# A change to a kernel

A Trainium2 kernel in Tile for eight cores. Each change is traced through the code before it is run; then its result is given, and at the end why.

## The inputs

From the reference program:

~~~python
kernel_name = 'mk_prb_d1_jaxref_r8_28bbe6'
~~~

The reference program's inputs, by name, type and shape, before any split over the cores:

~~~text
L0_attn_x: bfloat16 [4, 512, 256]
L0_attn_wq: bfloat16 [256, 256]
L0_attn_wk: bfloat16 [256, 256]
L0_attn_wv: bfloat16 [256, 256]
L0_attn_wo: bfloat16 [256, 256]
L0_ffn_gate_w: bfloat16 [64, 256]
L0_ffn_w_gate: bfloat16 [64, 256, 176]
L0_ffn_w_up: bfloat16 [64, 256, 176]
L0_ffn_w_down: bfloat16 [64, 176, 256]
L0_ffn_sw_gate: bfloat16 [256, 352]
L0_ffn_sw_up: bfloat16 [256, 352]
L0_ffn_sw_down: bfloat16 [352, 256]
~~~

## The kernel

This version passes the check below. Parts that the changes do not touch are left out, as marked.

~~~python
from contextlib import ExitStack
import numpy as np
import ml_dtypes
from concourse import mybir, bass
from concourse.libnrt import PhysicalAddress, get_dma_mask_from_physical, logical_to_physical_core_id
DT = mybir.dt
BF = DT.bfloat16
F32 = DT.float32
OP = mybir.AluOpType
ACT = mybir.ActivationFunctionType
GROUPS = [list(range(8))]
def input_shard_spec():
# ... lines 13 to 22 left out
def _consts():
    p = np.arange(128)
    idperm = np.zeros((128, 2, 8, 16), np.float32)
# ... lines 26 to 30 left out
    hsum = (p[:, None] // 32 == np.arange(64)[None, :] // 16).astype(np.float32)
    ca = np.concatenate([idperm.reshape(128, 256), dup, hsum], axis=1)
    inv = 10000.0 ** (-2.0 * np.arange(8, dtype=np.float64) / 16)
    d = p % 16
    ver = (p // 16) % 2
    ang = np.arange(512)[None, :].astype(np.float64) * inv[d // 2][:, None]
    sgn = np.where(d % 2 == 0, -1.0, 1.0)[:, None]
    kt = np.where(ver[:, None] == 0, np.cos(ang), np.sin(ang) * sgn)
    L = np.zeros((128, 4, 4, 32), np.float32)
    M = np.zeros((128, 2, 32, 4), np.float32)
# ... lines 41 to 48 left out
    mi = (1.0 - cs * cs).astype(np.float32).reshape(128, 1).view(bf)
    cl = np.concatenate([L.reshape(128, 512).astype(bf), M.reshape(128, 256).astype(bf), mi], axis=1)
    return ca.astype(bf), kt.astype(bf), cl
class Plan:
    def __init__(self, banks):
        self.tasks, self.names, self.banks, self.events = [], {}, banks, {}
        self.idle = None
    def event(self, name, at):
        self.events[name] = at
    def add(self, name, eng, dur, fn, deps=(), alloc=None, free=(), after=0.0):
# ... lines 59 to 63 left out
    def emit(self, order, engines):
        left = set(self.names)
        for item in order:
# ... lines 67 to 70 left out
            name, _, eng = name.partition("@")
            t = self.names[name]
            left.remove(name)
            if len(t["engs"]) > 1:
                t["fn"](engines[eng])
            else:
# ... lines 77 to 92 stand in the diff
    V, S, G, T, P_ = nc.vector, nc.scalar, nc.gpsimd, nc.tensor, nc.sync
    ca_np, kt_np, cl_np = _consts()
    ca_d = nc.inline_tensor(ca_np, name="cac")
# ... lines 96 to 99 left out
    with ExitStack() as es:
        K = es.enter_context(tc.sbuf_pool(name="const", bufs=1))
        W = es.enter_context(tc.sbuf_pool(name="work", bufs=2))
        banks = {n: es.enter_context(tc.psum_pool(name="bank_" + n, bufs=1)) for n in "abcdew"}
        def sb(shape, dt, name):
            return K.tile(shape, dt, name=name)
        def pm(shape, dt=F32):
            return banks[plan.slot].tile(shape, dt, name="bank_" + plan.slot)
# ... lines 108 to 113 left out
        xn_own = sb([128, 2, 256], BF, "xn_own")
        xn_all = sb([128, 8, 512], BF, "xn_all")
        y_tx = [sb([128, 256], BF, f"y_tx{j}") for j in range(2)]
# ... lines 117 to 125 left out
        sems = list(cc.sems)
        es.enter_context(tc.manual_schedule())
        def allgather(dst, src, sem):
            inc = cc.remote_dma_broadcast_einops(dst, src, remote_sem=sem, repeat="R p f -> S p R f")
            trig = cc.last_trigger
            cc.wait_inc(sem, inc, acquire=[dst])
            return trig
        def alltoall(dst, src, sem):
            inc = cc.remote_dma_broadcast_einops(dst[:], src[:], remote_sem=sem, rearrange="R P S F -> S P R F")
            trig = cc.last_trigger
            cc.wait_inc(sem, inc, acquire=[dst[:]])
            return trig
        ca = sb([128, 448], BF, "cat")
        xo = sb([128, 2, 256], BF, "xo")
        xp = sb([128, 2, 256], BF, "xp")
        gw = sb([64, 256], BF, "gw")
        kt = sb([128, 512], BF, "ktt")
        cl = sb([128, 770], BF, "clt")
        wraw = {n: sb([128, 256], BF, n + "_raw") for n in ("wk", "wq", "wv")}
# ... lines 145 to 149 left out
        swd = sb([128, 3, 256], BF, "swd")
        idperm = ca[:, 0:256]
        dup = ca[:, 256:384]
        hsum = ca[:, 384:448]
        Lc = cl[:, 0:512].rearrange("p (u s) -> p u s", u=4)
        emask = cl[:, 512:768]
        mi = cl[:, 768:770].bitcast(F32)
        def load_gu(j, w_i, n):
            return P_.dma_start(out=wgu[j][:, w_i],
                                in_=ins["L0_ffn_w_" + n][4 * j:4 * j + 4].rearrange("e (p k) i -> p e k i", k=2))
# ... lines 160 to 165 stand in the diff
        G.memset(warm[:], 0.0)
        hs = P_.partition_id() % 2
        hv = V.partition_id() % 2
        xv = x.rearrange("(h B p) f -> h p B f", h=2, B=2)
        S.dma_start(out=gw[:], in_=ins["L0_ffn_gate_w"][:, :])
        S.dma_start(out=wraw["wk"][:], in_=ins["L0_attn_wk"][:, :])
        P_.dma_start(out=xo[:], in_=xv[bass.ds(hs, 1)].rearrange("o p B f -> (o p) B f"))
        S.activation(warm[:, 1:2], warm[:, 0:1], ACT.Exp)
        S.dma_start(out=ca[:], in_=ca_d[:, :])
        sh_ = S.partition_id() % 2
# ... lines 176 to 181 left out
        ident_t = sb([128, 128], BF, "ident")
        ident = ident_t[:]
        ones_ = ones[:, 0:128]
# ... lines 185 to 196 left out
        vaug = sb([128, 4, 8, 17], BF, "vaug")
# ... lines 198 to 200 left out
        plan = Plan({"s": "ab", "mm": "cdeab"})
        for nm, at in (("gw", 10.95), ("wk", 11.45), ("xo", 12.0), ("ca", 12.4), ("xp", 12.8), ("wq", 13.0),
                       ("kt", 13.5), ("wv", 13.7), ("wgu0", 16.0), ("wd0", 20.8), ("cl", 21.4), ("wgu1", 23.4),
# ... lines 204 to 214 stand in the diff
                return fn
            return deco
        def evac(eng, dst, src):
            (eng.tensor_copy if eng is V else eng.copy)(dst, src)
        def any2(a, d):
            return {"ACT": a, "DVE": d}
# ... lines 221 to 225 left out
        def _():
            tl["gwT"] = pm([128, 2, 64], BF)
            for kk in range(2):
                T.transpose(tl["gwT"][:, kk, :], gw[:, kk::2], ident_t[0:64, 0:64])
        @task("gwT_e", "DVE", .13, ["gwT_t"], free=["gwT"])
        def _():
            V.tensor_copy(gwT[:], tl["gwT"][:])
        @task("sgw", "PE", .11, ["gwT_e"], ("mm", "sgw"))
        def _():
            tl["sgw"] = pm([128, 64])
            for kk in range(2):
                T.matmul(tl["sgw"][:], ones_, gwT[:, kk, :], start=kk == 0, stop=kk == 1)
        @task("cn0", "ACT", .10, ["sgw"])
        def _():
            S.activation(cn[:, 0, :], tl["sgw"][:], ACT.Copy, scale=-1.0 / 256)
        @task("cn1", "DVE", .14, ["cn0"], free=["sgw"])
        def _():
# ... lines 243 to 265 stand in the diff
            def _(kk=kk):
                tl["xoT", kk] = pm([128, 256], BF)
                for b in range(2):
                    T.transpose(tl["xoT", kk][:, b * 128:(b + 1) * 128], xo[:, b, kk::2], ident)
            @task(f"xoT_e{kk}", any2(.26, .2), 0, [f"xoT_t{kk}"], free=[f"xoT{kk}"])
            def _(eng, kk=kk):
                evac(eng, xoT[:, kk, :], tl["xoT", kk][:])
        @task("logit", "PE", .64, ["xoT_e0", "xoT_e1", "cn1"], ("mm", "pl"))
        def _():
            pl = tl["pl"] = pm([128, 512])
# ... lines 276 to 284 left out
        nmx = sb([128, 2], F32, "nmx")
        sm = sb([128, 2], F32, "sm")
        rsm = sb([128, 2], F32, "rsm")
        ex = sb([128, 2, 64], F32, "ex")
        @task("ge", "DVE", .66, ["logit"])
        def _():
            for b in range(2):
                V.max(m8[:, b, :], tl["pl"][:, b * 64:(b + 1) * 64])
            for b in range(2):
                V.tensor_scalar(sel_tx[:, :, b * 8:(b + 1) * 8],
                                tl["pl"][:, b * 64:(b + 1) * 64].rearrange("p (c e) -> p c e", e=8),
                                m8[:, b, 5:6], None, op0=OP.is_ge)
        @task("sel_x", "POOL", .06, ["ge"])
# ... lines 298 to 308 stand in the diff
        def late(inst, dep):
            tc.add_manual_dep(inst.ins, dep.ins.name,
                              mybir.DependencyInfo(mybir.DependencyClass.Sync, mybir.DependencyReason.DATA),
                              reason="load behind exchange")
        @task("nmx", "DVE", .07, ["ge", "pow_xo"])
        def _():
            V.scalar_tensor_tensor(nmx[:], m8[:, :, 0], -1.0, rso[:], op0=OP.mult, op1=OP.mult)
        for b in range(2):
            @task(f"ex{b}", "ACT", .385, ["nmx", "logit"], free=["pl"] if b else [])
            def _(b=b):
                S.activation(ex[:, b, :], tl["pl"][:, b * 64:(b + 1) * 64], ACT.Exp, bias=nmx[:, b:b + 1],
                             scale=rso[:, b:b + 1], accum_out=sm[:, b:b + 1])
        @task("w_t", "DVE", .55, ["ex0", "ex1"])
        def _():
            V.reciprocal(rsm[:], sm[:])
# ... lines 324 to 327 left out
        @task("w_x", "POOL", .06, ["w_t", "xn_x"])
        def _():
            alltoall(w_rx, w_tx, sems[2])
            late(load_d(0), tl["w_last"])
            late(P_.dma_start(out=cl[:], in_=cl_d[:, :]), tl["w_last"])
# ... lines 333 to 386 stand in the diff
                        tl["ps", n] = pm([128, 2, 2, 256])
# ... lines 388 to 410 stand in the diff
        G.memset(thr[:], (2 * 4 * 68.0) ** 2)
        bad = sb([128, 1], BF, "bad")
        gate = sb([128, 1], F32, "gate")
        flag_i = sb([1, 1], DT.int32, "flag_i")
        for i, n in enumerate(("wk", "wq")):
            @task(f"{n}_q", any2(.95, .65), 0, [f"{n}_r0", f"{n}_r1"])
            def _(eng, n=n):
                if eng is V:
                    V.tensor_tensor(sq[n][:], rot[n][:], rot[n][:], op=OP.mult)
                else:
                    S.activation(sq[n][:], rot[n][:], ACT.Square)
            @task(f"{n}_n", "PE", .5, [f"{n}_q", "ca"], ("mm", n + "_n"))
            def _(n=n):
                tl[n, "n"] = pm([128, 512])
                for qp in range(2):
                    T.matmul(tl[n, "n"][64 * qp:64 * qp + 64, :], hsum, sq[n][:, qp, :], start=True, stop=True,
                             tile_position=(0, 64 * qp), skip_group_check=True)
            @task(f"{n}_m", "DVE", .6, [f"{n}_n"], free=[n + "_n"])
            def _(i=i, n=n):
                V.tensor_reduce(mxn[:, i:i + 1], tl[n, "n"][:], axis=mybir.AxisListType.X, op=OP.max)
        @task("nmax", "DVE", .1, ["wk_m", "wq_m"])
        def _():
            V.scalar_tensor_tensor(bad[:], mxn[:, 1:2], mxn[:, 0:1], thr[:], op0=OP.mult, op1=OP.is_gt)
        @task("cnt", "PE", .1, ["nmax"], ("mm", "cnt"))
        def _():
            tl["cnt"] = pm([128, 1])
            T.matmul(tl["cnt"][:], ones_, bad[:], start=True, stop=True)
        @task("gate", "DVE", .13, ["cnt"], free=["cnt"])
        def _():
            V.tensor_scalar(gate[:], tl["cnt"][:], 0.5, None, op0=OP.is_lt)
            V.tensor_scalar(flag_i[:], tl["cnt"][0:1, :], 0.5, None, op0=OP.is_gt)
        @task("flag", "ALL", .35, ["gate"])
        def _():
            tl["flag"] = nc.values_load(flag_i[0:1, 0:1], engines=(mybir.EngineType.PE, mybir.EngineType.Activation,
                                                                  mybir.EngineType.DVE, mybir.EngineType.Pool),
                                        min_val=0, max_val=1, skip_runtime_bounds_check_because="is_gt gives 0 or 1")
        def slow_attention():
            bank = pm([128, 2, 512])
            sp, pt, po = bank[:, 0], bank[:, 1, 0:256].bitcast(BF), bank[:, 1, 256:273]
            for qp in range(2):
                T.matmul(sp, dup, q12[:, qp, :], start=True, stop=True)
                S.copy(qd[qp][:], sp)
                for h4 in range(4):
                    rr = slice(32 * h4, 32 * h4 + 32)
                    for qb in range(4):
                        n = (qb + 1) * 128
                        T.matmul(sp[:, 0:n], qd[qp][rr, qb * 128:n], kT[rr, qp, 0:n], start=True, stop=True,
                                 tile_position=(32 * h4, 0))
# ... lines 459 to 476 left out
        for qp in range(2):
            @task(f"dup{qp}", "PE", .3, ["wq_r0", "wq_r1"], ("mm", f"dup{qp}"))
            def _(qp=qp):
                tl["dup", qp] = pm([128, 512])
                T.matmul(tl["dup", qp][:], dup, q12[:, qp, :], start=True, stop=True)
# ... lines 482 to 489 left out
        def _():
            V.tensor_copy(sx[:, :, 1:16], sel_rx[:].rearrange("p r (B e) -> p e (r B)", B=2)[:, :, 0:15])
            V.tensor_tensor_scan(cum[:].rearrange("p e k -> p (e k)"), scan_a[:].rearrange("p a b -> p (a b)"),
                                 sx[:].rearrange("p e k -> p (e k)"), 0.0, op0=OP.mult, op1=OP.add)
        @task("pos", "PE", .2, ["scan"], ("mm", "pp"))
        def _():
            tl["pp"] = pm([128, 16, 8])
            T.matmul(tl["pp"][:], tri_t[:], sel_rx[:].rearrange("p r f -> p (r f)"), start=True, stop=False)
            T.matmul(tl["pp"][:], ones_, cum[:].rearrange("p e k -> p k e"), start=False, stop=True)
        @task("key", "DVE", .2, ["pos"], free=["pp"])
        def _():
            tl["key"] = V.scalar_tensor_tensor(key_tx[:].rearrange("p r f -> p (r f)"),
                                               tl["pp"][:].rearrange("p k e -> p (k e)"), 0.0,
                                               sel_rx[:].rearrange("p r f -> p (r f)"), op0=OP.min, op1=OP.mult)
# ... lines 504 to 517 left out
        wsl = sb([128, 2], F32, "wsl")
        hT, hgs, ths, ags, wm = {}, {}, {}, {}, {}
        for j in range(2):
# ... lines 521 to 539 left out
            def _(eng, j=j):
                evac(eng, xg[j][:].rearrange("p k a e -> p (k a e)"), tl["xg", j][:].rearrange("p k s -> p (k s)"))
# ... lines 542 to 549 left out
            def _(j=j):
                ths[j] = W.tile([128, 176], BF, name="eth")
                S.activation(ths[j][:], tl["gu", j][:, 0], ACT.Tanh, scale=0.5)
            @task(f"ag{j}", "DVE", .25, [f"th{j}"])
            def _(j=j):
                ags[j] = W.tile([128, 176], BF, name="eag")
                V.scalar_tensor_tensor(ags[j][:], ths[j][:], 1.0, tl["gu", j][:, 0], op0=OP.add, op1=OP.mult)
            @task(f"hg{j}", "DVE", .25, [f"ag{j}"], free=[f"gu{j}"])
            def _(j=j):
                hgs[j] = W.tile([128, 176], BF, name="ehg")
                V.scalar_tensor_tensor(hgs[j][:], ags[j][:], 0.5, tl["gu", j][:, 1], op0=OP.mult, op1=OP.mult)
            @task(f"ht{j}", "PE", .12, [f"hg{j}"], ("mm", f"ht{j}"))
            def _(j=j):
# ... lines 563 to 572 stand in the diff
                for q in range(4):
                    for g in range(4):
                        T.matmul(pw[32 * g:32 * g + 32, :], w_rx[:, 2 * q:2 * q + 2, :].rearrange("p r f -> p (r f)"),
                                 Dm[j][:, 4 * q + g].rearrange("p a e -> p (a e)"), start=q == 0, stop=q == 3,
                                 tile_position=(0, 32 * g))
            @task(f"wm{j}", "DVE", .2, [f"sa{j}"], free=[f"sa{j}"])
            def _(j=j):
                wm[j] = W.tile([128, 32, 4], BF, name="wm")
                V.tensor_tensor(wm[j][:].rearrange("p a e -> p (a e)"), tl["sa", j][:], emask[:, 128 * j:128 * j + 128],
                                op=OP.mult)
            @task(f"sb{j}", "PE", .1, [f"wm{j}"], ("mm", f"sb{j}"))
            def _(j=j):
                tl["sb", j] = pm([128, 1])
                for e4 in range(4):
                    T.matmul(tl["sb", j][32 * e4:32 * e4 + 32, :], wm[j][:, :, e4], ones[:, 0:1], start=True, stop=True,
                             tile_position=(0, 32 * e4))
            @task(f"ws{j}", "DVE", .07, [f"sb{j}"], free=[f"sb{j}"])
            def _(j=j):
                V.tensor_copy(wsl[:, j:j + 1], tl["sb", j][:])
            @task(f"yp{j}", "PE", .35, [f"hte{j}", f"wd{j}"], ("mm", f"yp{j}"))
            def _(j=j):
                yp = tl["yp", j] = pm([128, 256])
                for q in range(2):
# ... lines 596 to 620 stand in the diff
                    for gi in range(2):
                        h4 = 2 * gp + gi
                        rr = slice(32 * h4, 32 * h4 + 32)
                        T.matmul(sp[:, gi, o:o + n], kT[rr, qp, j * 128:(j + 1) * 128], qd[qp][rr, j * 128:512],
                                 start=o == 0, stop=True, tile_position=(32 * h4, 0), skip_group_check=True)
            @task(f"E{i}", "ACT", .9 if width == 512 else .69, [f"S{i}"] + ([f"E{i - 1}"] if i else []), free=[f"S{i}"])
            def _(i=i, width=width):
                tl["P", i] = W.tile([128, 2, 512], BF, name="P", bufs=12)
                S.activation(tl["P", i][:, :, 0:width], tl["S", i][:, :, 0:width], ACT.Exp, scale=0.25)
            @task(f"M{i}", "POOL", .35 * len(js), [f"E{i}"])
            def _(i=i, r=r):
                for j, o, n in r:
# ... lines 633 to 646 stand in the diff
                            T.matmul(o4[:, qb, 2 * gp + gi, :],
                                     tl["P", i][:, gi, o + (qb - j) * 128:o + (qb - j) * 128 + 128],
# ... lines 649 to 657 stand in the diff
                                rec[:].unsqueeze(3).broadcast_to([128, 4, 4, 16]), op=OP.mult)
        @task("slow", "ALL", .45, ["on0", "on1", "flag"], ("s", "slowA"), free=["slowA"])
        def _():
            with tc.If(tl["flag"] == 1, preferred_fallthrough_block=False):
                slow_attention()
        @task("oo", "DVE", .15, ["slow"])
        def _():
            V.tensor_copy(Oo[:], O[:, bass.ds(2 * hv, 2), :])
        @task("o_x", "POOL", .3, ["slow"])
        def _():
            for arm in tc.SwitchCoreId([mybir.EngineType.Pool], n=512):
# ... lines 669 to 674 left out
                dst = O_rx[:]
                cc.remote_dma(dst, O[:, 2 * hn:2 * hn + 2, :], remote_sem=sems[8], pid=tgt.pnc,
                              routing_id=tgt.rid, dma_engine_mask=get_dma_mask_from_physical(me, tgt.phys))
                cc.wait_inc(sems[8], bin(get_dma_mask_from_physical(tgt.phys, me)).count("1"), acquire=[dst])
        arrive("or", "o_x", .8)
        sh = sb([128, 3, 256], BF, "sh")
# ... lines 681 to 687 stand in the diff
                    for kk in range(2):
                        T.matmul(pg[:, w_i, :], wt[:, kk, q * 128:q * 128 + m], xnoT[:, kk, :],
                                 start=(kk == 0 and w_i == 0), stop=kk == 1, skip_group_check=True)
            @task(f"sth{q}", "ACT", .27, [f"sg{q}"])
            def _(q=q, m=m):
                sths[q] = W.tile([128, 256], BF, name="sth", bufs=3)
                S.activation(sths[q][0:m], tl["sg", q][:, 0], ACT.Tanh, scale=0.5)
            @task(f"sag{q}", "DVE", .335, [f"sth{q}"])
            def _(q=q, m=m):
                sags[q] = W.tile([128, 256], BF, name="sag", bufs=3)
                V.scalar_tensor_tensor(sags[q][0:m], sths[q][0:m], 1.0, tl["sg", q][:, 0], op0=OP.add, op1=OP.mult)
            @task(f"shh{q}", "DVE", .335, [f"sag{q}"], free=[f"sg{q}"])
            def _(q=q, m=m):
                V.scalar_tensor_tensor(sh[0:m, q, :], sags[q][0:m], 0.5, tl["sg", q][:, 1], op0=OP.mult, op1=OP.mult)
        comb = [sb([128, 2, 256], BF, f"comb{c}") for c in range(8)]
        feT = sb([128, 256], BF, "feT")
        fe = sb([128, 2, 8, 2, 2, 4], BF, "fe")
        @task("fe", "DVE", .4, ["keyr"])
        def _():
# ... lines 707 to 710 left out
            for b in range(2):
                V.tensor_tensor(fe[:, b, :, :, 0, :], fe[:, b, :, :, 1, :], fe[:, b, :, :, 1, :], op=OP.mult)
        @task("feT_t", "PE", .12, ["fe"], ("mm", "feT"))
        def _():
# ... lines 715 to 737 stand in the diff
                tl["pf"] = pm([128, 2, 256])
            T.matmul(tl["pf"][:, b, :], lhsT, rhs, start=first, stop=last, skip_group_check=True)
        @task("shd", "PE", .8, ["shh0", "shh1", "shh2", "swd"], ("mm", "pf"))
        def _():
            for b in range(2):
                for q in range(3):
                    m = 128 if q < 2 else 96
                    pf_mm(b, sh[0:m, q, b * 128:(b + 1) * 128], swd[0:m, q, :])
        woT = sb([128, 2, 256], BF, "woT")
        @task("wo_t", "PE", .22, ["wo"], ("mm", "wo"))
        def _():
            tl["wo"] = pm([128, 2, 256], BF)
            for ob in range(2):
                for fh in range(2):
                    T.transpose(tl["wo"][:, fh, ob * 128:(ob + 1) * 128], wo_raw[:, ob, fh * 128:(fh + 1) * 128], ident)
        @task("wo_e", "DVE", .4, ["wo_t"], free=["wo"])
        def _():
            V.tensor_copy(woT[:, 0:1, :], tl["wo"][:, bass.ds(hv, 1), :])
            V.tensor_copy(woT[:, 1:2, :], tl["wo"][:, bass.ds(1 - hv, 1), :])
        OT = sb([128, 2, 2, 128], BF, "OT")
        for w_, (src, dep) in enumerate(((Oo, ["oo"]), (O_rx, ["or"]))):
            @task(f"ot{w_}", "PE", .12, dep, ("mm", f"ot{w_}"))
            def _(w_=w_, src=src):
# ... lines 761 to 776 stand in the diff
        outv = out.rearrange("(r B p) f -> B p r f", r=8, B=2)
        for b in range(2):
            @task(f"f{b}", "DVE", .335, [f"cb0{b}", f"cb1{b}", "om1"], free=["pf"] if b else [])
            def _(b=b):
                V.tensor_tensor(f_tx[b][:], tl["pf"][:, b, :], xo[:, b, :], op=OP.add)
# ... lines 782 to 797 left out
~~~

## The check

Each version is built for the chip and then run in the instruction-level simulator with its race detector on. The run must end, and the outputs must be finite and agree with the reference within bounds. A version can fail by a data race, a semaphore race, a deadlock, NaN or inf, wrong values, a read of memory that it has not written, or a refusal by the build. The simulator fills memory that was never written with NaN and refuses most reads of bytes that still belong to an earlier tile. Tile gives a tile its slot at its first write; tiles of one tag take their slots in the order in which the code first writes them, while other ready work may be reordered; a deadlock over slots is found when the kernel is built.

## Change 1, to the kernel above

~~~diff
--- before.py
+++ after.py
@@ -77,16 +77,18 @@
                 t["fn"]()
         assert not left, left
 ORDER = """
-~3 gwT_t#c gwT_e ~1 sgw#c st_xo0 ~1 xoT_t1#a xoT_e1@DVE cn0 cn1 xoT_t0#b xoT_e0@DVE ~2 logit#c wv_t#d st_xo1 ag_xo
-st_xp0 ge pow_xo nb_xo st_xp1 xno wq_t#e sel_x wv_e@ACT xn_x wk_t#a wk_e@ACT ~3 xnT_t0#d ag_xp sel xn pow_xp nmx ex1
-wq_e@DVE scan xnT_e0@ACT nb_xp xnp0 ~2 pos#c xnp1 wq_p0#a wv_p0#d key xnT_t1#c D00 ex0 wq_r0 wk_p0#b w_t xnT_e1@ACT ~2
-wq_p1 wv_p1 wv_v0@ACT w_x D10 D01 wq_r1 wk_p1 g00#c g01 wk_r1 wq_q@ACT g10#e wk_r0 wv_v1@ACT wk_q@ACT xg0@DVE wq_n#d
-D11 key_x gu0#c th0 wq_m wk_n#a wk_m ag0 keyr nmax g11 fe dup1#d xg1@ACT cnt#a gate w dup0#b hg0 feT_t#e feT_e sg2#a
-sg1#c qd0@ACT S0#b sa1#e qd1@DVE sa0#d sth2 sag2 shh2 sth1 wm1 sag1 wm0 S1#a shh1 c1#e E0 E1 ce1@DVE S2#b E2 c7#d M0
-S3#a ce7@DVE M2 c3#c ce3@DVE c2#e E3 S4#b ce2@DVE c6#d S5#a M3 E4 ce6@DVE gu1#c sb0#e ws0 E5 S6#b ht0#d S7#a hte0 c0#e
-th1 M1 M4 c5#d ag1 hg1 ce0@DVE yp0#c y0 E6 S8#b ce5@DVE E7 ht1#e S9#a E8 hte1 c4#c flag V0#d M6 V1 sb1#e S10#b V2 y_x0
-E9 E10 ce4@DVE sg0#c S11#a V3 M7 sth0 V6#b ws1 V7 M5 sag0 E11 M9 V4 yp1#e y1 shh0 M8 V5 V8 yr0 V9 on0 M10 V10 M11 V11
-y_x1 wo_t#c on1 shd#e slow#a o_x oo or wo_e cb00 yr1 ot0#d cb11 ot1#c ote0 om0 cb10 ote1 om1 f0 cb01 f1 f_x0 f_x1
+~3 gwT_t#c gwT_e st_xo1 ~1 sgw#c st_xo0 ~1 xoT_t1#a xoT_t0#b wk_mean wk_c@ACT cn0 cn1 ag_xo pow_xo xoT_e1@ACT wk_t#d
+wk_e@DVE xoT_e0@ACT logit#c wq_mean wq_c@DVE xpT_t#d ge wk_p0#a sel_x nb_xo st_xp1 rsb0 xno0@DVE st_xp0 rsr0#e
+xno1@DVE ag_xp wv_mean ktr0 nmx xn_x wk_v0@ACT xpT_e@ACT wq_t#b wq_e@ACT sel wv_c@ACT scan ~4 pos#d pow_xp ex1 rsb1
+rsr1#e wk_r0 wq_p0#b key wv_t#d wv_e@ACT ktr1 D10 D00 wk_p1 wq_v0@ACT xnT_t#c xn wq_p1 wv_p0#d wk_r1 wq_r1 xnT_e@ACT
+ex0 wv_p1 g10#e wq_r0 D01 w_t g00#c wk_q@ACT wv_v00@ACT wk_n#a g01 wv_v01@ACT wq_q@ACT wv_v10@ACT D11 wk_m xg0@ACT
+wq_n#b wq_m g11 nmax cnt#c wv_v11@DVE xg1@ACT w_x gate dup0#a key_x dup1#d qd0@DVE gu0#c ~1 S0#a qd1@DVE th0 ag0 flag
+hg0 sg1#d w E0 sth1 M0 sag1 keyr S1#b gu1#c shh1 S2#a E1 E2 M1 th1 sa1#e S3#b wm1 fe V0 V1 ag1 M2 S4#a wo_t#d ht0#e
+hg1 E3 sa0#c S5#b E4 E5 ~1 S6#a E6 M3 wo_e M5 wm0 V2 hte0@DVE sb0#c yp0#d S7#b sg0#e ws0 E7 S8#a ht1#c y0@DVE V3 sth0
+M4 sag0 shh0 S9#b V4 y_x0 E8 V5 feT_t#d feT_e@DVE nb_xp E9 on0 M7 S10#a sg2#e M6 M9 M8 sb1#d E10 ws1 S11#b V6 yr0
+hte1@DVE c2#a E11 V7 ce20@ACT ce21@DVE V8 M10 sth2 c0#b V9 yp1#c ce00@ACT V10 M11 V11 ce01@ACT sag2 shh2 on1 c3#a
+y1@ACT ce30@ACT ce31@ACT c1#b ce10@DVE shd#c y_x1 ce11@ACT slow#a cb00 oo ot0#d ote0@ACT yr1 cb10 o_x or ot1#d
+ote1@ACT om0 cb11 om1 f0 f_x0 cb01 f1 f_x1
 """.split()
 def kernel(tc, ins, outs):
     nc = tc.nc
@@ -160,6 +162,7 @@
         def load_d(j):
             return P_.dma_start(out=wd[j][:],
                                 in_=ins["L0_ffn_w_down"][4 * j:4 * j + 4].rearrange("e (p k) f -> p e k f", k=2))
+        junk = sb([128, 256], BF, "junk")
         warm = sb([128, 2], F32, "warm")
         ones = sb([128, 256], BF, "ones")
         G.memset(ones[:, 0:256], 1.0)
@@ -204,11 +207,6 @@
                        ("wd1", 24.5), ("swgu", 25.7), ("swd", 26.2), ("wo", 26.6)):
             plan.event(nm, at)
         tl = {}
-        pw_ = banks["w"].tile([128, 512], F32, name="bank_w")
-        def keep_warm(n):
-            for _ in range(n):
-                T.matmul(pw_[:, 0:256], ones_, ones[:, 0:256], start=True, stop=True)
-        plan.idle = keep_warm
         def task(name, eng, dur, deps=(), alloc=None, free=(), after=0.0):
             def deco(fn):
                 plan.add(name, eng, dur, fn, deps, alloc, free, after)
@@ -243,23 +241,34 @@
             V.scalar_tensor_tensor(cn[:, 1, :], tl["sgw"][:], -1.0 / 256, cn[:, 0, :], op0=OP.mult, op1=OP.subtract)
         st = {n: (sb([128, 2, 6], F32, n + "_st"), sb([128, 2, 2], F32, n + "_mv"), sb([128, 2], F32, n + "_ve"),
                   sb([128, 2], F32, n + "_rs"), sb([128, 2], F32, n + "_nb")) for n in ("xo", "xp")}
-        for n, src in (("xo", xo), ("xp", xp)):
-            for b in range(2):
-                @task(f"st_{n}{b}", "DVE", .335, [n] + (["ge"] if (n, b) == ("xp", 1) else []))
-                def _(n=n, src=src, b=b):
-                    V.bn_stats(out=st[n][0][:, b, :], in_=src[:, b, :])
-            @task(f"ag_{n}", "DVE", .25, [f"st_{n}0", f"st_{n}1"])
-            def _(n=n):
-                for b in range(2):
-                    V.bn_aggr(out=st[n][1][:, b, :], in_=st[n][0][:, b, :])
-                V.tensor_scalar(st[n][2][:], st[n][1][:, :, 1], 1e-5, None, op0=OP.add)
+        sxp = sb([128, 2, 2], F32, "sxp")
+        for b in range(2):
+            @task(f"st_xo{b}", "DVE", .335, ["xo"])
+            def _(b=b):
+                V.bn_stats(out=st["xo"][0][:, b, :], in_=xo[:, b, :])
+            @task(f"st_xp{b}", "ACT", .9, ["xp"])
+            def _(b=b):
+                S.activation(junk[:], xp[:, b, :], ACT.Copy, accum_out=sxp[:, b, 0:1])
+                S.activation(junk[:], xp[:, b, :], ACT.Square, scale=1.0 / 16, accum_out=sxp[:, b, 1:2])
+        @task("ag_xo", "DVE", .35, ["st_xo0", "st_xo1"])
+        def _():
+            for b in range(2):
+                V.bn_aggr(out=st["xo"][1][:, b, :], in_=st["xo"][0][:, b, :])
+            V.tensor_scalar(st["xo"][2][:], st["xo"][1][:, :, 1], 1e-5, None, op0=OP.add)
+        @task("ag_xp", "DVE", .35, ["st_xp0", "st_xp1"])
+        def _():
+            mean, msq = st["xp"][1][:, :, 0], st["xp"][1][:, :, 1]
+            V.tensor_scalar(mean, sxp[:, :, 0], 1.0 / 256, None, op0=OP.mult)
+            V.tensor_tensor(msq, mean, mean, op=OP.mult)
+            V.scalar_tensor_tensor(st["xp"][2][:], sxp[:, :, 1], 1e-5, msq, op0=OP.add, op1=OP.subtract)
+        for n in ("xo", "xp"):
             @task(f"pow_{n}", "POOL", .66, [f"ag_{n}"])
             def _(n=n):
                 G.tensor_tensor(st[n][3][:], st[n][2][:], mhalf[:, 0:2], op=OP.pow)
             @task(f"nb_{n}", "DVE", .07, [f"pow_{n}"])
             def _(n=n):
                 V.scalar_tensor_tensor(st[n][4][:], st[n][1][:, :, 0], -1.0, st[n][3][:], op0=OP.mult, op1=OP.mult)
-        rso, nbo, rsp, nbp = st["xo"][3], st["xo"][4], st["xp"][3], st["xp"][4]
+        rso, nbo, rsp = st["xo"][3], st["xo"][4], st["xp"][3]
         xoT = sb([128, 2, 256], BF, "xoT")
         for kk in range(2):
             @task(f"xoT_t{kk}", "PE", .22, ["xo"], ("s", f"xoT{kk}"))
@@ -298,11 +307,14 @@
         def _():
             alltoall(sel_rx, sel_tx, sems[0])
         arrive("sel", "sel_x", 1.1)
-        @task("xno", "DVE", .52, ["nb_xo", "ge"])
-        def _():
-            for b in range(2):
-                V.tensor_scalar(xn_own[:, b, :], xo[:, b, :], rso[:, b:b + 1], nbo[:, b:b + 1], op0=OP.mult, op1=OP.add)
-        @task("xn_x", "POOL", .06, ["xno", "sel_x"])
+        for b in range(2):
+            @task(f"xno{b}", any2(.49, .26), 0, ["nb_xo", "logit"])
+            def _(eng, b=b):
+                if eng is V:
+                    V.tensor_scalar(xn_own[:, b, :], xo[:, b, :], rso[:, b:b + 1], nbo[:, b:b + 1], op0=OP.mult, op1=OP.add)
+                else:
+                    S.activation(xn_own[:, b, :], xo[:, b, :], ACT.Identity, bias=nbo[:, b:b + 1], scale=rso[:, b:b + 1])
+        @task("xn_x", "POOL", .06, ["xno0", "xno1", "sel_x"])
         def _():
             allgather(xn_all[:], xn_own[:].rearrange("p b f -> p (b f)"), sems[1])
         arrive("xn", "xn_x", 3.5)
@@ -333,54 +345,79 @@
             late(load_gu(1, 0, "gate"), tl["w_last"])
             late(load_gu(1, 1, "up"), tl["w_last"])
         arrive("w", "w_x", 3.0)
-        wT = {}
-        for n, e in (("wk", "ACT"), ("wq", "ACT")):
-            @task(f"{n}_t", "PE", .43, [n, "ca", "logit"], ("mm", n))
+        wT, wc = {}, {}
+        for n in ("wk", "wq", "wv"):
+            @task(f"{n}_mean", "ACT", .4, [n])
+            def _(n=n):
+                wc[n] = sb([128, 256], BF, n + "_c"), sb([128, 1], F32, n + "_mn")
+                S.activation(junk[:], wraw[n][:], ACT.Copy, scale=-1.0 / 256, accum_out=wc[n][1][:])
+            @task(f"{n}_c", any2(.4, .33), 0, [f"{n}_mean"])
+            def _(eng, n=n):
+                if eng is V:
+                    V.tensor_scalar(wc[n][0][:], wraw[n][:], wc[n][1][:], None, op0=OP.add)
+                else:
+                    S.activation(wc[n][0][:], wraw[n][:], ACT.Identity, bias=wc[n][1][:])
+        for n in ("wk", "wq"):
+            @task(f"{n}_t", "PE", .43, [f"{n}_c", "ca"], ("mm", n))
             def _(n=n):
                 tl[n] = pm([128, 2, 8, 2, 16], BF)
                 for kk in range(2):
                     for ver in range(2):
-                        T.transpose(tl[n][:, kk, :, ver, :], wraw[n][:, kk::2], idperm[:, ver * 128:ver * 128 + 128])
+                        T.transpose(tl[n][:, kk, :, ver, :], wc[n][0][:, kk::2], idperm[:, ver * 128:ver * 128 + 128])
             @task(f"{n}_e", any2(.48, .33), 0, [f"{n}_t"], free=[n])
             def _(eng, n=n):
                 wT[n] = sb([128, 2, 256], BF, n + "T")
                 evac(eng, wT[n][:].rearrange("p k c -> p (k c)"), tl[n][:].rearrange("p k h v d -> p (k h v d)"))
         wvT = sb([128, 2, 128], BF, "wvT")
-        @task("wv_t", "PE", .2, ["wv", "logit"], ("mm", "wv"))
+        @task("wv_t", "PE", .2, ["wv_c"], ("mm", "wv"))
         def _():
             tl["wv"] = pm([128, 2, 128], BF)
             for kk in range(2):
-                T.transpose(tl["wv"][:, kk, :], wraw["wv"][:, kk::2], ident)
+                T.transpose(tl["wv"][:, kk, :], wc["wv"][0][:, kk::2], ident)
         @task("wv_e", any2(.26, .2), 0, ["wv_t"], free=["wv"])
         def _(eng):
             evac(eng, wvT[:], tl["wv"][:])
-        xn_p = sb([128, 2, 256], BF, "xn_p")
-        @task("xnp0", "ACT", .49, ["nb_xp"])
-        def _():
-            S.activation(xn_p[:, 0, :], xp[:, 0, :], ACT.Identity, bias=nbp[:, 0:1], scale=rsp[:, 0:1])
-        @task("xnp1", "DVE", .26, ["nb_xp"])
-        def _():
-            V.tensor_scalar(xn_p[:, 1, :], xp[:, 1, :], rsp[:, 1:2], nbp[:, 1:2], op0=OP.mult, op1=OP.add)
         kT = sb([128, 2, 512], BF, "kT")
         q12 = sb([128, 2, 512], BF, "q12")
         qd = [sb([128, 512], BF, f"qd{i}") for i in range(2)]
         rot = {"wk": kT, "wq": q12}
-        xnT = [sb([128, 2, 256], BF, f"xnT{i}") for i in range(2)]
-        xnoT = xnT[0]
+        raw = {}
         col = [hv * 256, (1 - hv) * 256]
-        slv = [[bass.ds(h_ * 2, 2), bass.ds((1 - h_) * 2, 2)] for h_ in (sh_, hv)]
-        for w_, (src, dep) in enumerate(((xn_own, ["xno"]), (xn_p, ["xnp0", "xnp1"]))):
-            @task(f"xnT_t{w_}", "PE", .3, dep, ("mm", f"xnT{w_}"))
-            def _(w_=w_, src=src):
-                tl["xnT", w_] = pm([128, 2, 256], BF)
+        slv = [[[bass.ds(a_ * 2 + jb, 1) for jb in range(2)] for a_ in (h_, 1 - h_)] for h_ in (sh_, hv)]
+        xnoT = sb([128, 2, 256], BF, "xnoT")
+        xpT = sb([128, 2, 256], BF, "xpT")
+        xT = [xoT, xpT]
+        for nm, src, dst, dep in (("xpT", xp, xpT, ["xp"]), ("xnT", xn_own, xnoT, ["xno0", "xno1"])):
+            @task(nm + "_t", "PE", .3, dep, ("mm", nm))
+            def _(nm=nm, src=src):
+                tl[nm] = pm([128, 2, 256], BF)
                 for kk in range(2):
                     for b in range(2):
-                        T.transpose(tl["xnT", w_][:, kk, b * 128:(b + 1) * 128], src[:, b, kk::2], ident)
-            @task(f"xnT_e{w_}", any2(.48, .33), 0, [f"xnT_t{w_}"], free=[f"xnT{w_}"])
-            def _(eng, w_=w_):
-                evac(eng, xnT[w_][:], tl["xnT", w_][:])
+                        T.transpose(tl[nm][:, kk, b * 128:(b + 1) * 128], src[:, b, kk::2], ident)
+            @task(nm + "_e", any2(.48, .33), 0, [nm + "_t"], free=[nm])
+            def _(eng, nm=nm, dst=dst):
+                evac(eng, dst[:], tl[nm][:])
+        rsb = {n: sb([128, 2, 2], BF, n + "_rsb") for n in ("xo", "xp")}
+        ktr = [sb([128, 256], BF, f"ktr{w_}") for w_ in range(2)]
+        for w_, n in enumerate(("xo", "xp")):
+            @task(f"rsb{w_}", "DVE", .2, [f"pow_{n}"])
+            def _(n=n):
+                V.tensor_copy(rsb[n][:, :, 0], st[n][3][:])
+                V.tensor_tensor(rsb[n][:, :, 1], st[n][3][:], rsb[n][:, :, 0], op=OP.subtract)
+            @task(f"rsr{w_}", "PE", .3, [f"rsb{w_}"], ("mm", f"rsr{w_}"))
+            def _(w_=w_, n=n):
+                tl["rsr", w_] = pm([128, 2, 128])
+                for b in range(2):
+                    for i in range(2):
+                        T.matmul(tl["rsr", w_][:, b, :], rsb[n][:, b, i:i + 1].broadcast_to([128, 128]), ident,
+                                 start=i == 0 and b == 0, stop=i == 1, skip_group_check=True)
+            @task(f"ktr{w_}", "DVE", .36, [f"rsr{w_}", "kt"], free=[f"rsr{w_}"])
+            def _(w_=w_):
+                V.tensor_tensor(ktr[w_][:], tl["rsr", w_][:].rearrange("p a b -> p (a b)"), kt[:, bass.ds(col[w_], 256)],
+                                op=OP.mult)
+        for w_ in range(2):
             for n in ("wk", "wq"):
-                @task(f"{n}_p{w_}", "PE", .55, [f"xnT_e{w_}", f"{n}_e"] + ([f"{n}_p0"] if w_ else []),
+                @task(f"{n}_p{w_}", "PE", .55, (["xpT_e"] if w_ else ["xoT_e0", "xoT_e1"]) + [f"{n}_e"] + ([f"{n}_p0"] if w_ else []),
                       None if w_ else ("s", "ps" + n))
                 def _(w_=w_, n=n):
                     if not w_:
@@ -388,23 +425,37 @@
                     for qp in range(2):
                         for kk in range(2):
                             T.matmul(tl["ps", n][:, w_, qp, :], wT[n][:, kk, qp * 128:(qp + 1) * 128],
-                                     xnT[w_][:, kk, :], start=kk == 0 and qp == 0, stop=kk == 1, skip_group_check=True)
-                @task(f"{n}_r{w_}", "DVE", .62, [f"{n}_p{w_}", "kt"], free=["ps" + n] if w_ else [])
+                                     xT[w_][:, kk, :], start=kk == 0 and qp == 0, stop=kk == 1, skip_group_check=True)
+                if not w_:
+                    @task(f"{n}_v0", any2(.48, .6), 0, [f"{n}_p0"])
+                    def _(eng, n=n):
+                        raw[n] = sb([128, 2, 256], BF, n + "raw")
+                        evac(eng, raw[n][:], tl["ps", n][:, 0])
+                @task(f"{n}_r{w_}", "DVE", .62 if w_ else .335, [f"{n}_p1" if w_ else f"{n}_v0", f"ktr{w_}"],
+                      free=["ps" + n] if w_ else [])
                 def _(w_=w_, n=n):
-                    V.tensor_tensor(rot[n][:, :, bass.ds(col[w_], 256)], tl["ps", n][:, w_],
-                                    kt[:, bass.ds(col[w_], 256)].unsqueeze(1).broadcast_to([128, 2, 256]), op=OP.mult)
-            @task(f"wv_p{w_}", "PE", .3, [f"xnT_e{w_}", "wv_e"] + (["wv_p0"] if w_ else []), None if w_ else ("mm", "pv"))
+                    V.tensor_tensor(rot[n][:, :, bass.ds(col[w_], 256)], tl["ps", n][:, 1] if w_ else raw[n][:],
+                                    ktr[w_][:].unsqueeze(1).broadcast_to([128, 2, 256]), op=OP.mult)
+            @task(f"wv_p{w_}", "PE", .3, (["xpT_e"] if w_ else ["xoT_e0", "xoT_e1"]) + ["wv_e"] + (["wv_p0"] if w_ else []), None if w_ else ("mm", "pv"))
             def _(w_=w_):
                 if not w_:
                     tl["pv"] = pm([128, 4, 128])
                 for jb in range(2):
                     for kk in range(2):
-                        T.matmul(tl["pv"][:, 2 * w_ + jb, :], xnT[w_][:, kk, jb * 128:(jb + 1) * 128], wvT[:, kk, :],
+                        T.matmul(tl["pv"][:, 2 * w_ + jb, :], xT[w_][:, kk, jb * 128:(jb + 1) * 128], wvT[:, kk, :],
                                  start=(kk == 0 and jb == 0 and w_ == 0), stop=kk == 1, skip_group_check=True)
-            @task(f"wv_v{w_}", any2(.27, .34), 0, [f"wv_p{w_}"] + (["wv_v0"] if w_ else []), free=["pv"] if w_ else [])
-            def _(eng, w_=w_):
-                evac(eng, vaug[:, slv[eng is V][w_], :, 0:16],
-                     tl["pv"][:, 2 * w_:2 * w_ + 2, :].rearrange("p j (h d) -> p j h d", d=16))
+            for jb in range(2):
+                @task(f"wv_v{w_}{jb}", any2(.25, .2), 0,
+                      [f"wv_p{w_}", "pow_xp" if w_ else "pow_xo"] + ([f"wv_v{w_ if jb else 0}{1 - jb}"] if w_ or jb else []),
+                      free=["pv"] if w_ and jb else [])
+                def _(eng, w_=w_, jb=jb):
+                    dst = vaug[:, slv[eng is V][w_][jb], :, 0:16].rearrange("p o h d -> p (o h) d")
+                    src = tl["pv"][:, 2 * w_ + jb, :].rearrange("p (h d) -> p h d", d=16)
+                    rs = (rsp if w_ else rso)[:, jb:jb + 1]
+                    if eng is V:
+                        V.tensor_scalar(dst, src, rs, None, op0=OP.mult)
+                    else:
+                        S.activation(dst, src, ACT.Copy, scale=rs)
         sq = {n: sb([128, 2, 512], BF, n + "_sq") for n in ("wk", "wq")}
         mxn = sb([128, 2], F32, "mxn")
         thr = sb([128, 1], F32, "thr")
@@ -563,10 +614,10 @@
                 tl["ht", j] = pm([88, 2, 128], BF)
                 for q in range(2):
                     T.transpose(tl["ht", j][:, q, :], hgs[j][:, q::2], ident)
-            @task(f"hte{j}", "DVE", .2, [f"ht{j}"], free=[f"ht{j}"])
-            def _(j=j):
+            @task(f"hte{j}", any2(.26, .2), 0, [f"ht{j}"], free=[f"ht{j}"])
+            def _(eng, j=j):
                 hT[j] = W.tile([88, 2, 128], BF, name="eht")
-                V.tensor_copy(hT[j][:], tl["ht", j][:])
+                evac(eng, hT[j][:], tl["ht", j][:])
             @task(f"sa{j}", "PE", .35, ["w", "cl", f"D{j}0", f"D{j}1"], ("mm", f"sa{j}"))
             def _(j=j):
                 pw = tl["sa", j] = pm([128, 128])
@@ -596,25 +647,33 @@
                     for e4 in range(4):
                         T.matmul(yp[32 * e4:32 * e4 + 32], hT[j][:, q, 32 * e4:32 * e4 + 32], wd[j][:, e4, q, :],
                                  start=q == 0, stop=q == 1, tile_position=(0, 32 * e4))
-            @task(f"y{j}", "DVE", .39, [f"yp{j}", f"ws{j}"], free=[f"yp{j}"])
-            def _(j=j):
-                V.tensor_scalar(y_tx[j][:], tl["yp", j][:], wsl[:, j:j + 1], None, op0=OP.mult)
+            @task(f"y{j}", any2(.36, .39), 0, [f"yp{j}", f"ws{j}"], free=[f"yp{j}"])
+            def _(eng, j=j):
+                if eng is V:
+                    V.tensor_scalar(y_tx[j][:], tl["yp", j][:], wsl[:, j:j + 1], None, op0=OP.mult)
+                else:
+                    S.activation(y_tx[j][:], tl["yp", j][:], ACT.Copy, scale=wsl[:, j:j + 1])
             @task(f"y_x{j}", "POOL", .06, [f"y{j}"] + (["y_x0"] if j else ["key_x"]))
             def _(j=j):
                 allgather(y_rx[j][:], y_tx[j][:], sems[4 + j])
             arrive(f"yr{j}", f"y_x{j}", 2.1)
         sets = [(qp, gp, js) for qp in range(2) for gp in range(2) for js in ((0,), (1,), (2, 3))]
-        ov = {}
+        ov = banks["w"].tile([128, 512], F32, name="bank_w")
         Oo = sb([128, 2, 128], BF, "Oo")
+        o4 = ov[:, 0:272].rearrange("p (b h d) -> p b h d", b=4, h=4)
         def offs(js):
             o, r = 0, []
             for j in js:
                 r.append((j, o, 512 - 128 * j))
                 o += 512 - 128 * j
             return r, o
+        def keep_warm(n):
+            for _ in range(n):
+                T.matmul(ov[:, 272:512], ones_, ones[:, 0:240], start=True, stop=True, skip_group_check=True)
+        plan.idle = keep_warm
         for i, (qp, gp, js) in enumerate(sets):
             r, width = offs(js)
-            @task(f"S{i}", "PE", .26 if len(js) == 1 else .3, ["wk_r0", "wk_r1", f"qd{qp}"], ("s", f"S{i}"))
+            @task(f"S{i}", "PE", .3, ["wk_r0", "wk_r1", f"qd{qp}"], ("s", f"S{i}"))
             def _(i=i, qp=qp, gp=gp, r=r):
                 sp = tl["S", i] = pm([128, 2, 512])
                 for j, o, n in r:
@@ -633,14 +692,10 @@
                     G.affine_select(out=tl["P", i][:, :, o:o + 128], in_=tl["P", i][:, :, o:o + 128],
                                     pattern=[[0, 2], [1, 128]], compare_op=OP.is_ge, fill=0.0, base=0,
                                     channel_multiplier=-1)
-            @task(f"V{i}", "PE", .25 if len(js) == 1 and js[0] == 0 else .2,
-                  [f"M{i}", "wv_v0", "wv_v1"] + ([f"V{i - 1}"] if i % 6 else []),
-                  ("mm", f"ov{qp}") if i % 6 == 0 else None)
+            @task(f"V{i}", "PE", .25, [f"M{i}", "wv_v00", "wv_v01", "wv_v10", "wv_v11"] +
+                  ([f"V{i - 1}"] if i % 6 else ["on0"] if i else []))
             def _(i=i, qp=qp, gp=gp, r=r):
                 first = i % 6 == 0
-                if first:
-                    ov[qp] = pm([128, 512])
-                o4 = ov[qp][:, 0:272].rearrange("p (b h d) -> p b h d", b=4, h=4)
                 for j, o, n in r:
                     for gi in range(2):
                         for qb in range(j, 4):
@@ -649,9 +704,8 @@
                                      vaug[:, j, qp * 4 + 2 * gp + gi, :], start=first, stop=True, skip_group_check=True)
                             first = False
         for qp in range(2):
-            @task(f"on{qp}", "DVE", .57, [f"V{6 * qp + 5}"], free=[f"ov{qp}"])
+            @task(f"on{qp}", "DVE", .63, [f"V{6 * qp + 5}"])
             def _(qp=qp):
-                o4 = ov[qp][:, 0:272].rearrange("p (b h d) -> p b h d", b=4, h=4)
                 rec = W.tile([128, 4, 4], F32, name="rec")
                 V.reciprocal(rec[:], o4[:, :, :, 16])
                 V.tensor_tensor(O[:, :, 64 * qp:64 * qp + 64].rearrange("p b (h d) -> p b h d", d=16), o4[:, :, :, 0:16],
@@ -681,7 +735,7 @@
         sths, sags = {}, {}
         for q in range(3):
             m = 128 if q < 2 else 96
-            @task(f"sg{q}", "PE", .55, ["xnT_e0", "swgu"], ("mm", f"sg{q}"))
+            @task(f"sg{q}", "PE", .55, ["xnT_e", "swgu"], ("mm", f"sg{q}"))
             def _(q=q, m=m):
                 pg = tl["sg", q] = pm([m, 2, 256])
                 for w_i, wt in enumerate((swg, swu)):
@@ -715,23 +769,28 @@
             tl["feT"] = pm([128, 2, 128], BF)
             for b in range(2):
                 T.transpose(tl["feT"][:, b, :], fe[:, b].rearrange("p c j f e -> p (c j f e)"), ident)
-        @task("feT_e", "DVE", .2, ["feT_t"], free=["feT"])
-        def _():
-            V.tensor_copy(feT[:], tl["feT"][:].rearrange("p a b -> p (a b)"))
-        for c in range(8):
-            @task(f"c{c}", "PE", .27, ["feT_e", "cl"], ("mm", f"c{c}"))
+        @task("feT_e", any2(.26, .2), 0, ["feT_t"], free=["feT"])
+        def _(eng):
+            evac(eng, feT[:], tl["feT"][:].rearrange("p a b -> p (a b)"))
+        for c in range(4):
+            @task(f"c{c}", "PE", .37, ["feT_e", "cl"], ("s", f"c{c}"))
             def _(c=c):
-                t, u2 = c // 2, c % 2
-                pc = tl["c", c] = pm([128, 2, 256])
+                t2, u2 = c // 2, c % 2
+                pc = tl["c", c] = pm([128, 2, 2, 256])
                 for v in range(2):
-                    T.matmul(pc[:, v, :], Lc[32 * t:32 * t + 32, 2 * u2 + v, :], feT[32 * t:32 * t + 32, :],
-                             start=v == 0, stop=True, tile_position=(32 * t, 0), skip_group_check=True)
-            @task(f"ce{c}", any2(.58, .66), 0, [f"c{c}"], free=[f"c{c}"])
-            def _(eng, c=c):
-                if eng is V:
-                    V.tensor_scalar(comb[c][:], tl["c", c][:], mi, 0.0, op0=OP.add, op1=OP.max)
-                else:
-                    S.activation(comb[c][:], tl["c", c][:], ACT.Relu, bias=mi)
+                    for i in range(2):
+                        t = 2 * t2 + i
+                        T.matmul(pc[:, i, v, :], Lc[32 * t:32 * t + 32, 2 * u2 + v, :], feT[32 * t:32 * t + 32, :],
+                                 start=v == 0, stop=True, tile_position=(32 * t, 0), skip_group_check=True)
+            for i in range(2):
+                @task(f"ce{c}{i}", any2(.58, .66), 0, [f"c{c}"] + ([f"ce{c}0"] if i else []), free=[f"c{c}"] if i else [])
+                def _(eng, c=c, i=i):
+                    t2, u2 = c // 2, c % 2
+                    dst = comb[2 * (2 * t2 + i) + u2]
+                    if eng is V:
+                        V.tensor_scalar(dst[:], tl["c", c][:, i], mi, 0.0, op0=OP.add, op1=OP.max)
+                    else:
+                        S.activation(dst[:], tl["c", c][:, i], ACT.Relu, bias=mi)
         def pf_mm(b, lhsT, rhs, last=False):
             first = "pf" not in tl
             if first:
@@ -761,16 +820,16 @@
                 tl["ot", w_] = pm([128, 2, 128], BF)
                 for b in range(2):
                     T.transpose(tl["ot", w_][:, b, :], src[:, b, :], ident)
-            @task(f"ote{w_}", "DVE", .2, [f"ot{w_}"], free=[f"ot{w_}"])
-            def _(w_=w_):
-                V.tensor_copy(OT[:, w_], tl["ot", w_][:])
+            @task(f"ote{w_}", any2(.26, .2), 0, [f"ot{w_}"], free=[f"ot{w_}"])
+            def _(eng, w_=w_):
+                evac(eng, OT[:, w_], tl["ot", w_][:])
             @task(f"om{w_}", "PE", .27, [f"ote{w_}", "wo_e", "shd"] + (["om0"] if w_ else []))
             def _(w_=w_):
                 for b in range(2):
                     pf_mm(b, OT[:, w_, b, :], woT[:, w_, :])
         for j in range(2):
             for b in range(2):
-                @task(f"cb{j}{b}", "PE", .98, [f"yr{j}", "shd"] + [f"ce{c}" for c in range(8)])
+                @task(f"cb{j}{b}", "PE", .98, [f"yr{j}", "shd"] + [f"ce{c}{i}" for c in range(4) for i in range(2)])
                 def _(j=j, b=b):
                     for ec in range(8):
                         pf_mm(b, comb[ec][:, j, b * 128:(b + 1) * 128], y_rx[j][:, ec, :])
~~~

### Trace

1. Hunks in order.
- ORDER: new sequence and new bank letters, with one `~1` among the V tasks.
- `junk`: new [128,256] BF scratch.
- `bank_w`: the warm tile becomes `ov`. The warm matmuls move to columns 272:512 of the bank that now holds `o4`.
- Statistics of xp: moved to ACT with `accum_out`, using `sxp`.
- `xno`: split in two.
- Weights: centred by `_mean` and `_c` before transposing.
- `xn_p`: removed. `xpT`, `rsb`, `rsr`, `ktr` and `raw` are new, and `xnoT`, which was `xnT[0]`, is now a tile of its own.
- Rotation: now multiplies by `ktr`. `wv_v` is split in four.
- `hte`, `y`, `feT_e` and `ote`: get a choice of engine.
- `c0`..`c7`: become four two-bank tiles in "ab".
- `V`: accumulates in `bank_w`.

2. PSUM space. Banks a and b hold at most [128,2,512] F32, 4096 bytes, or two hardware banks each. The new `pc` of [128,2,2,256] F32 is also 4096 bytes. `rsr` is 1024 bytes in e. The sum is 2+2+1+1+1+1 = 8 banks, so it fits exactly.

3. Centring. `_mean` gives the sum of -w/256, and `_c` adds it. Then x·(w - mean w) = x·w - mean(x)·sum(w), which equals (x - mean x)·w. The factor rs enters k and q through `ktr` and v through `rs`. For xp, `scale=1.0 / 16` squared gives 1/256, so `sxp[:, :, 1]` is the mean square, and subtracting `msq` gives the variance. The algebra holds.

4. First reads of new names and tiles. `wc[n]` is created in `_mean`, which precedes `_c` in ORDER for wk, wq and wv. `raw[n]` is written in `_v0`, before `_r0`. `ktr0` precedes `wk_r0`, and `ktr1` precedes `wk_r1`. `xnoT` is written by `xnT_e`, before `sg1`. `junk` is written only on ACT and never read. Each read has an earlier writer.

5. Banks d and e early on. d: `wk_t#d` to `wk_e`, `xpT_t#d` to `xpT_e`, `pos#d` to `key`, `wv_t#d` to `wv_e`, then `wv_p0#d`. e: `rsr0#e` to `ktr0`, `rsr1#e` to `ktr1`, `g10#e`. Each new tenant comes after the last reader in the list.

6. Bank c. `sgw#c` ends with `cn1`, then `logit#c` makes `pl`. Its printed readers are `ge`, `ex1` and `ex0`. The next tenant is `xnT_t#c`. Where does `ex0` stand? The new list reads `ex1 rsb1 rsr1#e wk_r0 ... wq_v0@ACT xnT_t#c xn wq_p1 wv_p0#d wk_r1 wq_r1 xnT_e@ACT ex0`. So `ex0`, which reads `tl["pl"][:, 0:64]`, comes after both `xnT_t` and `xnT_e@ACT`.

7. Does `free=["pl"] if b else []` help? It belongs to the plan and marks `pl` free at `ex1`. The tile itself is released only after all its accessors, `ex0` included. The pool `bank_c` has `bufs=1` and one name, so `tl["xnT"]` can take the slot at its first write only after `ex0` has read.

8. Was this so before? The old list has `xnT_t1#c D00 ex0 ... xnT_e1@ACT`. There too the new tenant is written in the list before `ex0`, but on ACT `ex0` stands before `xnT_e1`. PE simply waited for ACT, and `ex0` needed only `nmx` and `logit`. That is no cycle.

9. The new cycle. `xnT_t` (PE) waits for the release of `pl`, hence for `ex0`. `ex0` (ACT) stands behind `xnT_e` (ACT); the Trainium skill states that the ScalarE queue is strict FIFO. `xnT_e` reads `tl["xnT"]`, so it waits for `xnT_t`. The circle closes under `tc.manual_schedule()` if it keeps each engine's code order. Could `ex0` be moved ahead as ready work? Its operands are ready, since `nmx` comes earlier, so a reordering scheduler could escape. The purpose of ORDER with `manual_schedule` points to kept order. The lines of `emit` that handle a list item are partly left out.

10. Warm matmuls in `bank_w`. `keep_warm` issues `start=True` on `ov[:, 272:512]`. The list has `V0 V1 ... E4 E5 ~1 S6#a ... V2`. V0 sets the bits with `start=first` once, and V1 adds j=1 for qb 1..3. The Trainium skill says that a first matmul clears the written-bits of the whole 2 KiB bank on the quadrants it writes, whichever columns it touches. Here that is all 128 partitions.

11. Following it: V2 (j=2 on qb 2 and 3, then j=3 on qb 3, heads gi 0 and 1, start false) finds clear bits and overwrites. The keys 0..255 vanish from those sums and from the denominator in column 16. The result is finite but wrong, and disjoint columns do not save it. V3 to V5 write other heads or find clear bits, where overwriting is right for the first j and adding follows. No `~` stands among V6..V11.

12. The rest. `V6` depends on `on0`, so the shared `o4` is not overwritten before it is read. c0..c3 alternate a, b after S10 and S11, with `E10` and `E11` before `c2#a` and `c0#b`. `c3#a` follows `ce21`, and `slow#a` follows `ce31`. These close.

13. Weighing. Two faults stand: the slot cycle over bank c, found at the build if ACT keeps list order, and the cleared bits in `bank_w`, seen only once the kernel runs. The cycle comes first. If the scheduler pulls `ex0` forward, wrong attention sums for qb 2 and 3 are the likely failure. The forecast is a deadlock over the slot of bank c.

Verdict before the run: it deadlocks (chance of passing: 10 in 100).

### Result

The version deadlocked.

~~~text
concourse.bass_interp.DeadlockException: Deadlock detected!
Tile bank_c_399 (needed by I-400, InstMatmult from kernel.py::396) is waiting for a slot of tag 'bank_c' (without tag= or offset=, a tile's tag is its name) of pool 'bank_c' (bufs=1); all of that tag's slots are held by bank_c_293.
If the tiles on a line above must be live at the same time, raise bufs= for their tag or give some of them another tag.
Core 0, ins I-401, InstMatmult from kernel.py::396 deadlocked waiting for instruction I-400, InstMatmult from kernel.py::396 to start in instruction I-401
Core 0, ins I-402, InstMatmult from kernel.py::396 deadlocked waiting for instruction I-401, InstMatmult from kernel.py::396 to start in instruction I-402
Core 0, ins I-404, InstMatmult from kernel.py::427 deadlocked waiting for instruction I-403, InstMatmult from kernel.py::396 to start in instruction I-404
Core 0, ins I-405, InstMatmult from kernel.py::427 deadlocked waiting for instruction I-404, InstMatmult from kernel.py::427 to start in instruction I-405
Core 0, ins I-406, InstMatmult from kernel.py::427 deadlocked waiting for instruction I-405, InstMatmult from kernel.py::427 to start in instruction I-406
Core 0, ins I-407, InstMatmult from kernel.py::427 deadlocked waiting for instruction I-405, InstMatmult from kernels/tile_own_2
~~~

## Trying a fix

Step 9 found it: bank_c_399 is tl["xnT"], I-400 its first transpose at line 396, and bank_c_293 is likely pl, held for ex0. ORDER must put ex0 before xnT_t. Step 11's cleared bits stay hidden behind it, so the ~1 between V1 and V2 goes too.

~~~diff
--- before.py
+++ after.py
@@ -81,9 +81,9 @@
 wk_e@DVE xoT_e0@ACT logit#c wq_mean wq_c@DVE xpT_t#d ge wk_p0#a sel_x nb_xo st_xp1 rsb0 xno0@DVE st_xp0 rsr0#e
 xno1@DVE ag_xp wv_mean ktr0 nmx xn_x wk_v0@ACT xpT_e@ACT wq_t#b wq_e@ACT sel wv_c@ACT scan ~4 pos#d pow_xp ex1 rsb1
-rsr1#e wk_r0 wq_p0#b key wv_t#d wv_e@ACT ktr1 D10 D00 wk_p1 wq_v0@ACT xnT_t#c xn wq_p1 wv_p0#d wk_r1 wq_r1 xnT_e@ACT
-ex0 wv_p1 g10#e wq_r0 D01 w_t g00#c wk_q@ACT wv_v00@ACT wk_n#a g01 wv_v01@ACT wq_q@ACT wv_v10@ACT D11 wk_m xg0@ACT
+rsr1#e wk_r0 wq_p0#b key wv_t#d wv_e@ACT ktr1 D10 D00 wk_p1 wq_v0@ACT ex0 xnT_t#c xn wq_p1 wv_p0#d wk_r1 wq_r1 xnT_e@ACT
+wv_p1 g10#e wq_r0 D01 w_t g00#c wk_q@ACT wv_v00@ACT wk_n#a g01 wv_v01@ACT wq_q@ACT wv_v10@ACT D11 wk_m xg0@ACT
 wq_n#b wq_m g11 nmax cnt#c wv_v11@DVE xg1@ACT w_x gate dup0#a key_x dup1#d qd0@DVE gu0#c ~1 S0#a qd1@DVE th0 ag0 flag
 hg0 sg1#d w E0 sth1 M0 sag1 keyr S1#b gu1#c shh1 S2#a E1 E2 M1 th1 sa1#e S3#b wm1 fe V0 V1 ag1 M2 S4#a wo_t#d ht0#e
-hg1 E3 sa0#c S5#b E4 E5 ~1 S6#a E6 M3 wo_e M5 wm0 V2 hte0@DVE sb0#c yp0#d S7#b sg0#e ws0 E7 S8#a ht1#c y0@DVE V3 sth0
+hg1 E3 sa0#c S5#b E4 E5 S6#a E6 M3 wo_e M5 wm0 V2 hte0@DVE sb0#c yp0#d S7#b sg0#e ws0 E7 S8#a ht1#c y0@DVE V3 sth0
 M4 sag0 shh0 S9#b V4 y_x0 E8 V5 feT_t#d feT_e@DVE nb_xp E9 on0 M7 S10#a sg2#e M6 M9 M8 sb1#d E10 ws1 S11#b V6 yr0
 hte1@DVE c2#a E11 V7 ce20@ACT ce21@DVE V8 M10 sth2 c0#b V9 yp1#c ce00@ACT V10 M11 V11 ce01@ACT sag2 shh2 on1 c3#a
~~~

With ex0 ahead of xnT_t, ge, ex1 and ex0 all precede the next tenant of bank c; nmx and logit still precede ex0. Walking banks a to e shows every other tenant behind its predecessor's printed readers. No warm matmul now falls inside V0 to V5 or V6 to V11, so the written-bits survive. No space is added. What remains is numerical risk in the centred weights and anything in left-out lines. Chance of passing: 82 in 100.

The patched version passed the check.

The run confirms that the patched ORDER builds and gives right values in the check; it was not run on a chip. The patch cures the slot cycle. The holder `bank_c_293` is `pl`: before `xnT_t#c` the failing ORDER gives bank c to `gwT_t`, then to `sgw` and last to `logit`, which writes `pl`. "ORDER must put ex0 before xnT_t" is too strong: any place before `xnT_e@ACT` breaks that cycle, as in the kernel before the change. The second edit gives up one warm-up filler. No run tested it alone, so the fault in `bank_w` stays unproven, and how `~` is handled rests on left-out lines.

## Why change 1 failed

The deciding rule is Tile's: a tile takes a slot at its first write, and the only slot of `bank_c` (`bufs=1`) frees only after every reader of its holder. Before the change, `ex0` stood ahead of `xnT_e1@ACT`, so ACT could run it while PE waited. Nothing in the printed tasks required that order: `free=["pl"] if b else []` marks `pl` free at `ex1`, and nothing tied `ex1` to `ex0`.

On a chip. The build stops while the instructions are being ordered, so no program exists and nothing reaches a chip.

The trace in hindsight. The forecast was right. Step 9 decided it, resting on step 6's order and step 7's point that the plan's free releases nothing by itself. Two steps are loose, though their conclusions hold. Step 8 passes over `pos#c`, which in the old list is the tenant that follows `pl`; its reader `key` is on DVE, and the ACT work ahead of `ex0`, and all that it and `ex0` wait for, stands before `pos#c` in the list, so there is still no cycle. In step 11 only the j=2 matmuls of V2 find clear bits and overwrite; j=3 then adds on qb 3, and the lost keys are the same.

Step 9's doubt, whether a reordering scheduler could pull `ex0` forward, is settled: it was not.

The second fault of steps 10 and 11 was never seen in a run. The build of the failing version stopped first, and the patched version has no `~` between V0 and V5 or between V6 and V11. The pass fits that reasoning but does not show that the removed `~1` would have failed the check.

To carry over. When a hand-ordered list reuses a single-slot PSUM bank, place every reader of the old tile, not only the one marked `free`, ahead of any instruction on its engine that waits, directly or through other engines, for the new tile's first write. If `free` sits on one of several readers, check that this reader depends on the others.
